# A change to a kernel

A Trainium2 kernel in raw Bass. Each change is traced through the code before it is run; then its result is given, and at the end why.

## The inputs

The reference program's inputs, by name, type and shape:

~~~text
x: float32 [384, 1024]
src: int32 [12672]
dst: int32 [12672]
edge_type_5: int32 [12672]
L0_gnn_edge_type_weights: float32 [4]
L0_gnn_wq: float32 [1024, 1024]
L0_gnn_bq: float32 [1024]
L0_gnn_wk: float32 [1024, 1024]
L0_gnn_bk: float32 [1024]
L0_gnn_wv: float32 [1024, 1024]
L0_gnn_bv: float32 [1024]
L0_gnn_wiq: float32 [1024, 1024]
L0_gnn_biq: float32 [1024]
L0_gnn_wik: float32 [1024, 1024]
L0_gnn_bik: float32 [1024]
L0_gnn_wiv: float32 [1024, 1024]
L0_gnn_biv: float32 [1024]
L0_gnn_wo: float32 [1024, 1024]
L0_gnn_bo: float32 [1024]
L0_ffn_W1: float32 [4096, 1024]
L0_ffn_b1: float32 [4096]
L0_ffn_W2: float32 [1024, 4096]
L0_ffn_b2: float32 [1024]
~~~

## The kernel

This version passes the check below. Parts that the changes do not touch are left out, as marked.

~~~python
import itertools
from contextlib import ExitStack
import concourse.bass as bass
from concourse import mybir
F32 = mybir.dt.float32
F32R = mybir.dt.float32r
BF16 = mybir.dt.bfloat16
F16 = mybir.dt.float16
I32 = mybir.dt.int32
ALU = mybir.AluOpType
ACT = mybir.ActivationFunctionType
AX = mybir.AxisListType
P = 128
N = 384
NT = N // P
D = 1024
KO = D // P
HD = 64
PAIRS = D // (2 * HD)
F = 4 * D
FT = F // P
E = 12672
CH = E // P
CPI = 16
TABLES = 5
CPT = -(-CH // TABLES)
CELL_BLOCKS = (0, 4, *range(16, CH, CPI))
COLUMNS = [t * CPT + c for c in range(CPT) for t in range(TABLES) if t * CPT + c < CH]
LOSER = float(1 << 18)
COMPARED = (range(0, 5), range(5, 11), range(11, 16))
STAGE1, STAGE2, STAGE3 = 3 * KO, 4 * KO, 4 * KO + 2 * PAIRS
HALVES = 2 * FT
G_STAGE1, G_VALUES, G_PAIRS = (1, 3, 2, 3, 2, 3, 2, 2), (2, 2, 2, 2, 2, 2, 1, 1), 4
ETYPES = 4
EPS = 1e-5
UNSET = -3.0e38
NEAREST = 2.0 ** -126
WO_BY_POOL = (3, 4, 6, 7)
WO_IN_SLOT = (1, 2, 0)
H_SCALE = 1024.0
H_SUM_MAX = 1024.0
BANK_PROJ, BANK_SCORE, BANK_TURN, BANK_PV = 0, 3, 5, (7, 6)
BANK_GSUM = 7
BANK_VALUES = (3, 4, 5, 6, 7, 2)
BANK_HID, BANK_Y = 0, 2
VALUE_PARTS = [(n, c) for n in range(NT) for c in range(2)]
H_BANKS = ((6, 7), (0, 1), (6, 7))
Y_PARTS = [(n, c) for n in range(NT) for c in range(2)]
Y_BY_POOL = ((0, 1), (1, 1))
Y_ORDER = (0, 2, 1, 4, 3, 5)
def wait(eng, sem, value):
    if not (isinstance(value, int) and value <= 0):
        eng.wait_ge(sem, value)
def gnn_ffn_kernel(nc, x, edge_rows, edge_cols, edge_w, w_slabs, biases, bo, ffn_slabs, b1, b2, out):
    ctx = ExitStack()
    early, edges, pairs = ExitStack(), ExitStack(), ExitStack()
    late = ExitStack()
    with ctx:
        def sb(name, shape, dt, scope=ctx):
            return scope.enter_context(nc.sbuf_tensor(name, shape, dt))
        def sem(name):
            return ctx.enter_context(nc.semaphore(name))
        xs = sb("xs", [P, NT, D], F32)
        raw = sb("raw", [P, 3, D], F32)
        w_hi = sb("w_hi", [P, 3, D], F32R)
        w_lo = sb("w_lo", [P, 3, D], F32R)
        hT_hi = sb("hT_hi", [P, KO, N], F32R)
        hT_lo = sb("hT_lo", [P, KO, N], F32R)
        stream = sb("stream", [P, 4, D], F32)
        bias = sb("bias", [P, 6, KO], F32)
        b1c = sb("b1c", [P, FT], F32)
# ... lines 72 to 81 left out
        hs = sb("hs", [P, 8], F32)
# ... lines 83 to 90 left out
        mask_n = sb("mask_n", [P, NT, N], F32, early)
        probs = sb("probs", [P, 6, N], F32, early)
# ... lines 93 to 96 left out
        first_table = sb("first_table", [P, NT, N], F32, edges)
# ... lines 98 to 102 left out
        zeros = sb("zeros", [P, NT, N], F32, edges)
# ... lines 104 to 106 left out
        later_n = sb("later_n", [P, CPI], F32, edges)
        cell = sb("cell", [P, CH], I32, edges)
        value = sb("value", [P, CH], F32, edges)
        table_sb = [zeros, *(sb(f"table_sb{t}", [P, NT, N], F32, edges) for t in range(2, TABLES))]
        edges.close()
        q2_hi = sb("q2_hi", [P, N], F32R, pairs)
        q2_lo = sb("q2_lo", [P, N], F32R, pairs)
# ... lines 114 to 131 left out
        act_lo = sb("act_lo", [P, 2, N], F16, late)
        late.close()
        bank = [ctx.enter_context(nc.psum_tensor(f"bank{i}", [P, 512], F32)) for i in range(8)]
        v2_of = [v2[:, :, :, 2 * h:2 * h + 2].rearrange("p n a b c -> p n a (b c)") for h in range(2)]
        key_dram = nc.dram_tensor("key_scratch", [CH * P], F32, kind="Internal").ap()
        tables = [nc.dram_tensor(f"mask_table{t}", [N * N, 1], F32, kind="Internal").ap() for t in range(TABLES)]
        key_bc = probs[:, 0:6, :].rearrange("p a b -> p (a b)")
        x_in = [sem(f"x_in{n}") for n in range(NT)]
        ew_in = sem("ew_in")
        edges_in, const_in, rows_in = sem("edges_in"), sem("const_in"), sem("rows_in")
        raw_in = [sem(f"raw_in{j}") for j in range(3)]
        key_out, key_in = sem("key_out"), sem("key_in")
        gamma_in = [sem(f"gamma_in{u}") for u in range(4)]
        consts = sem("consts")
        key_made = sem("key_made")
        pre = sem("pre")
        a_pre = sem("a_pre")
        w_hi_made, w_lo_made, slab_done = sem("w_hi_made"), sem("w_lo_made"), sem("slab_done")
# ... lines 150 to 158 left out
        keys_used, cells_made, values_made = sem("keys_used"), sem("cells_made"), sem("values_made")
        ew_made, first_made = sem("ew_made"), sem("first_made")
        first_cells = sem("first_cells")
        tables_set = sem("tables_set")
        scattered = [sem(f"scattered{t}") for t in range(TABLES)]
        table_in = [sem(f"table_in{t}") for t in range(TABLES)]
        mask_made = [sem(f"mask_made{n}") for n in range(NT)]
        scored, score_max, exped, inv_made, normed = (
            sem("scored"), sem("score_max"), sem("exped"), sem("inv_made"), sem("normed"))
# ... lines 168 to 174 left out
        b1_max, b1_all = sem("b1_max"), sem("b1_all")
# ... lines 176 to 185 left out
        def w2_ready(eng, i, j):
            if i < 2:
                eng.wait_ge(w_lo_made, STAGE2 + 2 * i + j + 1)
            else:
                eng.wait_ge(pool_lo, 2 * i + j - 2)
        @block.sync
        def _(sp):
            sp.dma_start(ew[:], edge_w.partition_broadcast(P)).then_inc(ew_in, 16)
            for n in range(NT):
                sp.dma_start(xs[:, n], x[n * P:(n + 1) * P]).then_inc(x_in[n], 16)
            sp.dma_start(rows_i[:], edge_rows).then_inc(rows_in, 16)
            sp.dma_start(raw[:, 0], w_slabs[0]).then_inc(raw_in[0], 16)
            sp.dma_start(cols_i[:], edge_cols).then_inc(edges_in, 16)
            sp.dma_start(bias[:], biases).then_inc(const_in, 16)
            sp.dma_start(raw[:, 1], w_slabs[1]).then_inc(raw_in[1], 16)
            sp.wait_ge(key_made, 1)
            sp.dma_start(key_dram.rearrange("(c p) -> c p", p=P), key_rows[:]).then_inc(key_out, 16)
            sp.wait_ge(key_out, 16)
            sp.dma_start(key_bc[:, 0:CPI * P],
                         key_dram[0:CPI * P].partition_broadcast(P)).then_inc(key_in, 16)
            sp.dma_start(raw[:, 2], w_slabs[2]).then_inc(raw_in[2], 16)
            sp.wait_ge(first_made, NT + 1)
            sp.dma_start(tables[0].rearrange("(n p m) o -> p n (m o)", n=NT, p=P), first_table[:]).then_inc(tables_set, 16)
            for t in range(1, TABLES):
                sp.dma_start(tables[t].rearrange("(n p m) o -> p n (m o)", n=NT, p=P), zeros[:]).then_inc(tables_set, 16)
            sp.dma_start(b1c[:], b1).then_inc(const_in, 16)
            def fetch_keys(b):
                n = min(CPI, CH - b * CPI)
                sp.wait_ge(keys_used, b)
                sp.dma_start(key_bc[:, 0:n * P],
                             key_dram[b * CPI * P:(b * CPI + n) * P].partition_broadcast(P)).then_inc(key_in, 16)
            def fetch_gamma(g):
                if g < 4:
                    sp.wait_ge(ln_turned, KO)
                else:
                    sp.wait_ge(gamma_done, g - 3)
                sp.dma_start(stream[:, g % 4], ffn_slabs[g]).then_inc(gamma_in[g % 4], 16)
            gammas = itertools.count()
            def fetch_slab(s):
                sp.wait_ge(w_lo_made, s - 2)
                sp.dma_start(raw[:, s % 3], w_slabs[s]).then_inc(raw_in[s % 3], 16)
            for i in range(KO):
                for j in range(3):
                    fetch_slab(3 * i + 3 + j)
                    if j < G_STAGE1[i]:
                        fetch_gamma(next(gammas))
                if 0 <= i < CH // CPI:
                    fetch_keys(i + 1)
            for k in range(KO - 1):
                if k < KO - 3:
                    fetch_slab(STAGE1 + 3 + k)
                for _ in range(G_VALUES[k]):
                    fetch_gamma(next(gammas))
            def fetch_pair(i, j):
                if i < 2:
                    sp.wait_ge(w_lo_made, STAGE2 - 2 + 2 * i + j + (i == 1))
                else:
                    w2_ready(sp, i - 1, j)
                slot = (2, 0)[j]
                sp.dma_start(raw[:, slot], w_slabs[STAGE2 + 2 * i + j]).then_inc(raw_in[slot], 16)
            for j in range(2):
                fetch_pair(0, j)
            for _ in range(G_VALUES[KO - 1]):
                fetch_gamma(next(gammas))
            sp.wait_ge(w_lo_made, STAGE2)
            sp.dma_start(raw[:, 1], w_slabs[STAGE3 + 2]).then_inc(raw_in[1], 16)
            for i in range(1, PAIRS + 1):
                for j in range(2):
                    fetch_pair(i, j)
                    for _ in range(G_PAIRS // 2):
                        fetch_gamma(next(gammas))
            for k in range(3, KO):
                slot = WO_IN_SLOT[k % 3]
                if k < 6:
                    sp.wait_ge(pool_lo, (1, 2 * PAIRS - 2, 2 * PAIRS - 1)[k - 3])
                else:
                    sp.wait_ge(wo_lo_made[k - 6], 1)
                sp.dma_start(raw[:, slot], w_slabs[STAGE3 + k]).then_inc(raw_in[slot], 16)
                if k == 4:
                    sp.wait_ge(slab_done, STAGE3)
                    sp.dma_start(bor[:], bo.partition_broadcast(P)).then_inc(bo_in, 16)
            sp.dma_start(b2r[:], b2.partition_broadcast(P)).then_inc(b2_in, 16)
            def fetch_ffn(t, u):
                for m in range(2):
                    if isinstance(t, int) and t < 2:
                        sp.wait_ge(gamma_done, HALVES)
                    else:
                        sp.wait_ge(tern_made, t * 2 + m - 3)
                    sp.dma_start(stream[:, 2 * m + u], ffn_slabs[t + m * FT]).then_inc(ffn_in[m][u], 16)
# ... lines 275 to 279 left out
            for k in Y_ORDER:
                n, c = Y_PARTS[k]
                sp.wait_ge(y_ready[k], 1)
                sp.dma_start(out[n * P:(n + 1) * P, c * 512:(c + 1) * 512],
                             xs[:, n, c * 512:(c + 1) * 512]).then_inc(out_done, 16)
            sp.wait_ge(out_done, 16 * len(Y_PARTS))
        @block.gpsimd
        def _(pool):
# ... lines 288 to 295 left out
            def step(ins):
                pcount[0] += 1
                ins.then_inc(p_pre, 1)
                pool.wait_ge(p_pre, pcount[0])
            g.memset(zeros[:], 0.0).then_inc(first_made, 1)
            step(g.memset(first_table[:], UNSET))
            pool.wait_ge(consts, 3)
            step(g.tensor_scalar(off_diag[:], ident[:], 0.0, UNSET, ALU.is_equal, ALU.mult))
            pool.wait_ge(ew_in, 16)
            pool.wait_ge(a_pre, 3)
            step(g.tensor_scalar(ew_n[:, 0], ew[:], 0.0, None, ALU.max))
            step(g.tensor_tensor(ew_n[:, 1], ew_n[:, 0], ew_s[:, 2], ALU.add))
            g.tensor_scalar(ew_n[:, 2], ew_n[:, 1], 8.0, NEAREST, ALU.mult, ALU.max).then_inc(ew_made, 1)
            pool.wait_ge(ew_made, 1)
            step(g.tensor_scalar(on_diag[:], ident[:], ew_n[:, 2, ETYPES - 1:ETYPES], None, ALU.mult))
            for n in range(NT):
                g.tensor_tensor(first_table[:, n, n * P:(n + 1) * P], on_diag[:], off_diag[:],
                                ALU.add).then_inc(first_made, 1)
            pool.wait_ge(h_made, 2 * NT)
            pool.wait_ge(w_hi_made, 1)
            g.tensor_tensor(w_lo[:, 0], raw[:, 0], w_hi[:, 0].bitcast(F32), ALU.subtract).then_inc(w_lo_made, 1)
            pool.wait_ge(edges_in, 16)
            step(g.tensor_scalar(value[:], cols_i[:, 2], 0.0, ew_n[:, 2, ETYPES - 1:ETYPES], ALU.is_equal, ALU.mult))
            for t in range(ETYPES):
                step(g.tensor_scalar(picked[:], cols_i[:, 2], float(t + 1), ew_n[:, 2, t:t + 1], ALU.is_equal, ALU.mult))
                step(g.tensor_tensor(value[:], value[:], picked[:], ALU.add))
            pool.wait_ge(tables_set, 16 * TABLES)
            for c in range(CH):
                t, n = c % TABLES, c // TABLES
                if c in CELL_BLOCKS:
                    pool.wait_ge(cells_made, CELL_BLOCKS.index(c) + 1)
                if n:
                    pool.wait_ge(scattered[t], 16 * n)
                g.indirect_dma_start(out=tables[t], out_offset=bass.IndirectOffsetOnAxis(ap=cell[:, c:c + 1], axis=0),
                                     in_=value[:, c:c + 1], in_offset=None, bounds_check=N * N - 1,
                                     oob_is_err=False).then_inc(scattered[t], 16)
            for t, dest in enumerate((mask_n, *table_sb)):
                pool.wait_ge(scattered[t], 16 * len(range(t, CH, TABLES)))
                g.dma_start(dest[:], tables[t].rearrange("(n p m) o -> p n (m o)", n=NT, p=P)).then_inc(table_in[t], 16)
            pool.wait_ge(b1_max, 1)
            g.partition_all_reduce(hs[:, 1:2], hs[:, 0:1], P, bass.bass_isa.ReduceOp.max).then_inc(b1_all, 1)
            halved = itertools.count(1)
            def split_slot(slot, loads, done):
                pool.wait_ge(raw_in[slot], 16 * loads)
                pool.wait_ge(slab_done, done)
                g.tensor_copy(w_hi[:, slot], raw[:, slot]).then_inc(pool_hi, 1)
                pool.wait_ge(pool_hi, next(halved))
                g.tensor_tensor(w_lo[:, slot], raw[:, slot], w_hi[:, slot].bitcast(F32),
                                ALU.subtract).then_inc(pool_lo, 1)
            split_slot(1, KO + 4, STAGE2)
            for i in range(2, PAIRS + 1):
                split_slot(2, KO + 3 + i, STAGE2 + 2 * i - 1)
                split_slot(0, KO + 4 + i, STAGE2 + 2 * i)
            for k in WO_BY_POOL:
                pool.wait_ge(w_hi_made, STAGE2 + 4 + k - 2)
                g.tensor_tensor(wo_lo[:, k - 3], raw[:, WO_IN_SLOT[k % 3]], wo_hi[:, k - 3].bitcast(F32),
                                ALU.subtract).then_inc(wo_lo_made[k - 3], 1)
            pool.wait_ge(bo_in, 16)
            pool.wait_ge(h_made, 2 * NT)
            for n in range(NT):
                g.tensor_tensor(xs[:, n], xs[:, n], bor[:], ALU.add).then_inc(bo_added, 1)
            pool.wait_ge(b2_in, 16)
            for n in range(NT):
                pool.wait_ge(h2_made[n], 2)
                g.tensor_tensor(xs[:, n], xs[:, n], b2r[:], ALU.add).then_inc(b2_added, 1)
            pool.wait_ge(b2_added, NT)
            for i, (n, c) in enumerate(Y_BY_POOL):
                at = slice(c * 512, (c + 1) * 512)
                pool.wait_ge(y_scaled, i + 1)
                g.tensor_tensor(xs[:, n, at], xs[:, n, at], raw[:, n, at],
                                ALU.add).then_inc(y_ready[Y_PARTS.index((n, c))], 1)
        @block.scalar
        def _(eng):
            a = nc.scalar
            count = [0]
            def step(ins):
                count[0] += 1
                ins.then_inc(a_pre, 1)
                eng.wait_ge(a_pre, count[0])
# ... lines 375 to 391 left out
            def root(k, tiles):
                eng.wait_ge(var_made, k + 1)
                a.activation(ln_s[:, 1, tiles], ln_s[:, 0, tiles], ACT.Sqrt, scale=0.25).then_inc(sd_made, 1)
            root(0, slice(0, NT))
            def split(s):
                eng.wait_ge(raw_in[s % 3], (s // 3 + 1) * 16)
                wait(eng, slab_done, s - 2)
                a.activation(w_hi[:, s % 3], raw[:, s % 3], ACT.Copy).then_inc(w_hi_made, 1)
# ... lines 400 to 407 left out
            def magnitudes():
                g = next(gammas)
                eng.wait_ge(gamma_in[g % 4], (g // 4 + 1) * 16)
                a.activation(stream[:, g % 4], stream[:, g % 4], ACT.Abs,
                             accum_out=gacc[:, g:g + 1]).then_inc(gamma_done, 1)
            eng.wait_ge(const_in, 32)
            for i in range(KO):
                for j in range(3):
                    split(3 * i + j + 2)
                    if j < G_STAGE1[i]:
                        magnitudes()
                    eng.wait_ge(slab_done, 3 * i + j + 1)
                    a.activation(qkv_hi[j][:, i], bank[BANK_PROJ + j][:, 0:N], ACT.Identity,
                                 bias=bias[:, j, i:i + 1]).then_inc(proj_hi_made, 1)
            for k in range(KO):
                split(STAGE1 + k + 2)
                for _ in range(G_VALUES[k]):
                    magnitudes()
            eng.wait_ge(slab_done, STAGE2)
            for b, (n, c) in zip(BANK_VALUES, VALUE_PARTS):
                a.activation(v2[:, n, 4 * c:4 * c + 4, 0:4:3],
                             bank[b][:].rearrange("p (a b c) -> p a b c", a=4, b=2), ACT.Copy).then_inc(v2_hi_made, 1)
            def stage2(i):
                p = i - 1
                project, attend = i < PAIRS, i > 0
                def split_out(k):
                    if i == PAIRS:
                        slot = WO_IN_SLOT[k % 3]
                        eng.wait_ge(raw_in[slot], 16 * ((KO + 5, KO + 12, KO + 13)[k % 3] + k // 6))
                        eng.wait_ge(slab_done, STAGE3)
                        a.activation(wo_hi[:, k - 3], raw[:, slot], ACT.Copy).then_inc(w_hi_made, 1)
                def split_pair(j):
                    if i == 0:
                        s, slot = STAGE2 + 2 + j, (2, 0)[j]
                        eng.wait_ge(raw_in[slot], 16 * (KO + 4 + j))
                        eng.wait_ge(slab_done, STAGE2 + 1 + j)
                        a.activation(w_hi[:, slot], raw[:, slot], ACT.Copy).then_inc(w_hi_made, 1)
                def gamma():
                    if project:
                        magnitudes()
                def exp(k):
                    if attend:
                        eng.wait_ge(score_max, p * 6 + k + 1)
                        a.activation(probs[:, k], probs[:, k], ACT.Exp, bias=sm[:, 0, k:k + 1], scale=-1.0,
                                     accum_out=sm[:, 2, k:k + 1]).then_inc(exped, 1)
                def turn(k):
                    if attend:
                        n, h = k // 2, k % 2
                        eng.wait_ge(turned_done, p * 6 + k + 1)
                        a.activation(pT_hi[h][:, :, n * P:(n + 1) * P],
                                     bank[BANK_TURN + (k + 1) % 2][:, 0:N].rearrange("p (a b) -> p a b", a=NT),
                                     ACT.Copy).then_inc(turn_hi, 1)
                def pv_move(q, h):
                    if 0 <= q < PAIRS:
                        rows, others = slice(HD * h, HD * h + HD), slice(HD * (1 - h), HD * (1 - h) + HD)
                        eng.wait_ge(pv_done, q * 2 + h + 1)
                        a.activation(pv_tail[rows], bank[BANK_PV[h]][others, 0:N], ACT.Copy).then_inc(pv_moved, 1)
                def pv_out(q, h):
                    if 0 <= q < PAIRS:
                        rows = slice(HD * h, HD * h + HD)
                        eng.wait_ge(pv_summed, q * 2 + h + 1)
                        a.activation(hT_hi[rows, q], pv_whole[rows], ACT.Copy).then_inc(pv_hi, 1)
                def project_out(j):
                    if project:
                        eng.wait_ge(slab_done, STAGE2 + 2 * i + j + 1)
                        wait(eng, scored, p * 6 + 6)
                        a.activation((q2_hi, k2_hi)[j][:], bank[BANK_PROJ + j][:, 0:N], ACT.Identity,
                                     bias=bias[:, 3 + j, i:i + 1]).then_inc(proj_hi_made, 1)
                pv_move(p - 1, 1)
                exp(0)
                pv_out(p - 1, 1)
                exp(1)
                gamma()
                split_out(3)
                exp(2)
                exp(3)
                turn(0)
                turn(1)
                gamma()
                split_out(4)
                exp(4)
                turn(2)
                project_out(0)
                split_pair(0)
                exp(5)
                split_out(5)
                turn(3)
                gamma()
                split_out(6)
                turn(4)
                turn(5)
                project_out(1)
                split_pair(1)
                gamma()
                pv_move(p, 0)
                pv_out(p, 0)
                split_out(7)
# ... lines 505 to 509 left out
            def signs(t, u, m):
                eng.wait_ge(ffn_in[m][u], (t // 2 + 1) * 16 if isinstance(t, int) else t * 8 + 16 - 8 * u)
                wait(eng, tern_made, t * 2 + m - 3)
                a.activation(sgn[:, m, u], stream[:, 2 * m + u], ACT.Sign, bias=thr[:, m:m + 1]).then_inc(sgn_made, 1)
            def ln_high(n):
                for half in range(2):
                    eng.wait_ge(ln_turned, KO + 2 * n + half + 1)
                    a.activation(h2_hi[:, half * 4:half * 4 + 4, n * P:(n + 1) * P],
                                 bank[H_BANKS[n][half]][:].rearrange("p (a b) -> p a b", a=4), ACT.Copy,
                                 scale=H_SCALE).then_inc(ln_hi, 1)
# ... lines 520 to 529 left out
            def relu(t, u):
                eng.wait_ge(hid_done, t + 1)
                wait(eng, act_lo_made, t - 1)
                a.activation(act[:, u], bank[BANK_HID + u][:, 0:N], ACT.Relu, bias=b1s[:, bass.ds(t, 1)],
                             scale=hs[:, 4:5]).then_inc(relu_done, 1)
                eng.wait_ge(relu_done, t + 1)
                wait(eng, y_step, t - 1)
                a.activation(act_hi[:, u], act[:, u], ACT.Copy).then_inc(act_hi_made, 1)
# ... lines 538 to 550 left out
        def _(dve):
            v = nc.vector
            count = [0]
            def step(ins):
                count[0] += 1
                ins.then_inc(pre, 1)
                dve.wait_ge(pre, count[0])
            def row_keys():
                dve.wait_ge(rows_in, 16)
                v.scalar_tensor_tensor(out=key_rows[:], in0=rows_i[:, 0], scalar=float(N), in1=rows_i[:, 1],
                                       op0=ALU.mult, op1=ALU.add).then_inc(key_made, 1)
            def edge_keys():
                dve.wait_ge(edges_in, 16)
                step(v.scalar_tensor_tensor(out=key_col[:], in0=cols_i[:, 0], scalar=float(N), in1=cols_i[:, 1],
                                            op0=ALU.mult, op1=ALU.add))
            def scales(k, tiles):
                v.tensor_scalar(ln_s[:, 0, tiles], mv[:, tiles, 1], EPS, None, ALU.add).then_inc(var_made, 1)
                dve.wait_ge(sd_made, k + 1)
                step(v.reciprocal(ln_s[:, 2, tiles], ln_s[:, 1, tiles]))
                step(v.tensor_tensor(ln_s[:, 3, tiles], ln_s[:, 2, tiles], ln_s[:, 0, tiles], ALU.mult))
                step(v.scalar_tensor_tensor(out=ln_s[:, 4, tiles], in0=ln_s[:, 3, tiles], scalar=0.25,
                                            in1=ln_s[:, 1, tiles], op0=ALU.mult, op1=ALU.add))
                v.reciprocal(ln_s[:, 5, tiles], ln_s[:, 4, tiles]).then_inc(scale_made, 1)
                dve.wait_ge(scale_made, k + 1)
            def normalized(h, n, half, made):
                at = slice(half * D // 2, (half + 1) * D // 2)
                v.tensor_scalar(h[:, n, at], xs[:, n, at], mv[:, n, 0:1], ln_s[:, 5, n:n + 1], ALU.subtract,
                                ALU.mult).then_inc(made, 1)
# ... lines 579 to 592 left out
            def split(s):
                dve.wait_ge(w_hi_made, s + 1)
                v.tensor_tensor(w_lo[:, s % 3], raw[:, s % 3], w_hi[:, s % 3].bitcast(F32),
                                ALU.subtract).then_inc(w_lo_made, 1)
            def compare(b, chunks):
                first, n = b * CPI, min(CPI, CH - b * CPI)
                chunks = range(chunks[0], min(chunks[-1] + 1, n))
                if not chunks:
                    return
                if chunks[0] == 0:
                    dve.wait_ge(key_in, b * 16 + 16)
                    wait(dve, cells_made, b + (b > 0))
                for c in chunks:
                    ins = v.scalar_tensor_tensor(out=key_bc[:, c * P:(c + 1) * P], in0=key_bc[:, c * P:(c + 1) * P],
                                                 scalar=key_col[:, first + c:first + c + 1], in1=later[:],
                                                 op0=ALU.is_equal, op1=ALU.mult, accum_out=later_n[:, c:c + 1])
                if chunks[-1] == n - 1 or (b == 0 and chunks[-1] == 3):
                    done = chunks[-1] + 1
                    since = 4 if b == 0 and done > 4 else 0
                    ins.then_inc(*((keys_used, 1) if done == n else (first_cells, 1)))
                    if done == n:
                        dve.wait_ge(keys_used, b + 1)
                    else:
                        dve.wait_ge(first_cells, 1)
                    at = slice(first + since, first + done)
                    v.scalar_tensor_tensor(out=cell[:, at], in0=later_n[:, since:done], scalar=LOSER, in1=key_col[:, at],
                                           op0=ALU.mult, op1=ALU.add).then_inc(cells_made, 1)
# ... lines 620 to 623 left out
            def low_of(out_ap, made, j, b):
                dve.wait_ge(proj_hi_made, made)
                return v.scalar_tensor_tensor(out=out_ap[0], in0=bank[BANK_PROJ + j][:, 0:N], scalar=b,
                                              in1=out_ap[1].bitcast(F32), op0=ALU.add, op1=ALU.subtract)
            def low_q(s):
                i, j = s // 3, s % 3
                low_of((qkv_lo[j][:, i], qkv_hi[j][:, i]), s + 1, j, bias[:, j, i:i + 1]).then_inc(proj_lo_made, 1)
# ... lines 631 to 635 left out
            for s in range(1, STAGE1):
                low_q(s - 1)
                split(s + 2)
                if s >= 3:
                    compare(s // 3, COMPARED[s % 3])
                if s == 2:
                    dve.wait_ge(const_in, 32)
                    v.tensor_reduce(hs[:, 0:1], b1c[:], AX.X, ALU.max, apply_absolute_value=True).then_inc(b1_max, 1)
            low_q(STAGE1 - 1)
            for s in range(STAGE1, STAGE2):
                split(s + 2)
            for k, (b, (n, c)) in enumerate(zip(BANK_VALUES, VALUE_PARTS)):
                dve.wait_ge(v2_hi_made, k + 1)
                v.tensor_tensor(v2[:, n, 4 * c:4 * c + 4, 1:3], bank[b][:].rearrange("p (a b c) -> p a b c", a=4, b=2),
                                v2[:, n, 4 * c:4 * c + 4, 0:4:3].bitcast(F32), ALU.subtract).then_inc(v2_lo_made, 1)
            def hidden_scale():
                dve.wait_ge(b1_all, 1)
                step(v.tensor_scalar(hs[:, 2:3], hs[:, 1:2], H_SUM_MAX, None, ALU.add))
                step(v.tensor_scalar(hsi[:, 0:1], hs[:, 2:3].bitcast(I32), 23, None, ALU.logical_shift_right))
                step(v.tensor_scalar(hsi[:, 1:2], hsi[:, 0:1], -1.0, 268.0, ALU.mult, ALU.add))
                step(v.tensor_scalar(hsi[:, 2:3], hsi[:, 0:1], 14.0, None, ALU.subtract))
                step(v.tensor_scalar(hs[:, 3:4].bitcast(I32), hsi[:, 1:2], 23, None, ALU.logical_shift_left))
                step(v.tensor_scalar(hs[:, 5:6].bitcast(I32), hsi[:, 2:3], 23, None, ALU.logical_shift_left))
                step(v.tensor_scalar(hs[:, 4:5], hs[:, 3:4], 1.0 / H_SCALE, None, ALU.mult))
                step(v.tensor_scalar(b1s[:], b1c[:], hs[:, 3:4], None, ALU.mult))
            def make_mask(n):
                for t in range(1, TABLES):
                    dve.wait_ge(table_in[t - 1], 16)
                    dve.wait_ge(table_in[t], 16)
                    ins = v.copy_predicated(mask_n[:, n], table_sb[t - 1][:, n].bitcast(I32), table_sb[t - 1][:, n])
                    if t < TABLES - 1:
                        step(ins)
                    else:
                        ins.then_inc(mask_made[n], 1)
            def stage2(i):
                p = i - 1
                project, attend = i < PAIRS, i > 0
                def mask_scores(k):
                    if attend:
                        dve.wait_ge(scored, p * 6 + k + 1)
                        if p == 0:
                            dve.wait_ge(mask_made[k // 2], 1)
                        v.tensor_tensor_reduce(probs[:, k], bank[BANK_SCORE + k % 2][:, 0:N], mask_n[:, k // 2],
                                               -0.125, 3.4e38, ALU.add, ALU.min, sm[:, 0, k:k + 1]
                                               ).then_inc(score_max, 1)
                def norm(k):
                    if attend:
                        dve.wait_ge(exped, p * 6 + k + 1)
                        v.reciprocal(sm[:, 1, k:k + 1], sm[:, 2, k:k + 1]).then_inc(inv_made, 1)
                        dve.wait_ge(inv_made, p * 6 + k + 1)
                        v.tensor_scalar(probs[:, k], probs[:, k], sm[:, 1, k:k + 1], None, ALU.mult).then_inc(normed, 1)
                def turn(k):
                    if attend:
                        n, h = k // 2, k % 2
                        at = slice(n * P, (n + 1) * P)
                        dve.wait_ge(turn_hi, p * 6 + k + 1)
                        v.tensor_tensor(pT_lo[h][:, :, at],
                                        bank[BANK_TURN + (k + 1) % 2][:, 0:N].rearrange("p (a b) -> p a b", a=NT),
                                        pT_hi[h][:, :, at].bitcast(F32), ALU.subtract).then_inc(turn_lo, 1)
                def pv_sum(q, h):
                    if 0 <= q < PAIRS:
                        rows = slice(HD * h, HD * h + HD)
                        dve.wait_ge(pv_moved, q * 2 + h + 1)
                        wait(dve, pv_lo, q * 2 + h)
                        v.scalar_tensor_tensor(out=pv_whole[rows], in0=bank[BANK_PV[h]][rows, 0:N],
                                               scalar=bias[rows, 5, q:q + 1], in1=pv_tail[rows],
                                               op0=ALU.add, op1=ALU.add).then_inc(pv_summed, 1)
                def pv_out(q, h):
                    if 0 <= q < PAIRS:
                        rows = slice(HD * h, HD * h + HD)
                        dve.wait_ge(pv_hi, q * 2 + h + 1)
                        v.tensor_tensor(hT_lo[rows, q], pv_whole[rows], hT_hi[rows, q].bitcast(F32),
                                        ALU.subtract).then_inc(pv_lo, 1)
                def project_out(j):
                    if project:
                        low_of(((q2_lo, k2_lo)[j][:], (q2_hi, k2_hi)[j][:]), STAGE1 + 2 * i + j + 1, j,
                               bias[:, 3 + j, i:i + 1]).then_inc(proj_lo_made, 1)
                def split_pair(j):
                    if i == 0:
                        slot = (2, 0)[j]
                        dve.wait_ge(w_hi_made, STAGE2 + 3 + j)
                        v.tensor_tensor(w_lo[:, slot], raw[:, slot], w_hi[:, slot].bitcast(F32),
                                        ALU.subtract).then_inc(w_lo_made, 1)
                def sum_magnitudes():
                    dve.wait_ge(gamma_done, HALVES)
                    for m in range(2):
                        ins = v.tensor_reduce(gsum[:, m:m + 1], gacc[:, m * FT:(m + 1) * FT], AX.X, ALU.add)
                    ins.then_inc(gsum_made, 1)
                def thresholds():
                    dve.wait_ge(gsum_all, 1)
                    step(v.tensor_scalar(gsum[:], bank[BANK_GSUM][:, 0:2], 1.0 / (F * D), None, ALU.mult))
                    v.tensor_scalar(thr[:], gsum[:], EPS, 0.5, ALU.add, ALU.mult).then_inc(gsum_all, 1)
# ... lines 728 to 760 left out
                if i == PAIRS:
                    pv_sum(p, 1)
                    pv_out(p, 1)
            stage2(0)
            for n in range(NT):
                make_mask(n)
            for i in range(1, PAIRS + 1):
                stage2(i)
            hidden_scale()
            def ternary(t, u, m):
                dve.wait_ge(sgn_made, t * 2 + m + 1)
                if m == 0:
                    wait(dve, hid_done, t - 1)
                else:
                    wait(dve, y_step, t - 1)
                v.scalar_tensor_tensor(out=tern[:, m, u], in0=stream[:, 2 * m + u], scalar=thr[:, m:m + 1],
                                       in1=sgn[:, m, u], op0=ALU.is_gt, op1=ALU.min).then_inc(tern_made, 1)
            def residual(k):
                n, c = Y_PARTS[k]
                at = slice(c * 512, (c + 1) * 512)
                dve.wait_ge(bo_added, n + 1)
                dve.wait_ge(o_done, k + 1)
                v.tensor_tensor(xs[:, n, at], xs[:, n, at], bank[k][:], ALU.add).then_inc(x_added, 1)
            def statistics(k):
                n, c = Y_PARTS[k]
                dve.wait_ge(x_added, k + 1)
                return v.bn_stats(stats[:, n, c], xs[:, n, c * 512:(c + 1) * 512])
            def ln_low(n):
                for half in range(2):
                    at = (slice(None), slice(half * 4, half * 4 + 4), slice(n * P, (n + 1) * P))
                    dve.wait_ge(ln_hi, KO + 2 * n + half + 1)
                    v.scalar_tensor_tensor(out=h2_lo[at], in0=bank[H_BANKS[n][half]][:].rearrange(
                        "p (a b) -> p a b", a=4), scalar=H_SCALE, in1=h2_hi[at],
                        op0=ALU.mult, op1=ALU.subtract).then_inc(ln_lo, 1)
# ... lines 795 to 819 left out
            def act_low(t, u):
                dve.wait_ge(act_hi_made, t + 1)
                v.tensor_tensor(act_lo[:, u], act[:, u], act_hi[:, u], ALU.subtract).then_inc(act_lo_made, 1)
# ... lines 823 to 848 left out
            def passes(outp, l_hi, l_lo, r_hi, r_lo, first, last):
                t_.matmul(outp, l_hi, r_hi, start=first, stop=False)
                t_.matmul(outp, l_hi, r_lo, start=False, stop=False)
                return t_.matmul(outp, l_lo, r_hi, start=False, stop=last)
            def project(j, slot, r_hi, r_lo, kos):
                for ko in kos:
                    w = slice(ko * P, (ko + 1) * P)
                    ins = passes(bank[BANK_PROJ + j][:, 0:N], w_hi[:, slot, w], w_lo[:, slot, w], r_hi[:, ko], r_lo[:, ko],
                                 ko == 0, ko == KO - 1)
                if kos[-1] == KO - 1:
                    ins.then_inc(slab_done, 1)
# ... lines 860 to 872 left out
            def project1(i, j):
                wait(pe, proj_lo_made, i * 3 + j - 2)
                pe.wait_ge(w_lo_made, i * 3 + j + 1)
                project(j, j, hT_hi, hT_lo, range(KO))
# ... lines 877 to 919 left out
                def proj(part):
                    j, kos = part // 3, ((0, 1, 2), (3, 4, 5), (6, 7))[part % 3]
                    if do_project:
                        if part % 3 == 0:
                            pe.wait_ge(proj_lo_made, STAGE1 + (2 * i - 1 + j if i else 0))
                            w2_ready(pe, i, j)
                        project(j, (2, 0)[j], qkv_hi[j], qkv_lo[j], kos)
                    else:
                        for y in range(3):
                            out_part(y, (part,))
# ... lines 930 to 946 left out
                def turn(k):
                    if not attend:
                        return
                    pe.wait_ge(normed, p * 6 + k + 1)
                    if k == 0:
                        wait(pe, pv_summed, p * 2)
                    else:
                        wait(pe, turn_lo, p * 6 + k - 1)
                    for n in range(NT):
                        ins = t_.transpose(bank[BANK_TURN + (k + 1) % 2][:, n * P:(n + 1) * P],
                                           probs[:, k, n * P:(n + 1) * P], ident[:])
                    ins.then_inc(turned_done, 1)
# ... lines 959 to 998 left out
            def turn_tile(n):
                for half in range(2):
                    pe.wait_ge(h2_made[n], half + 1)
                    if n == 2:
                        pe.wait_ge(ln_lo, KO + half + 1)
                    for k in range(4):
                        ko = half * 4 + k
                        ins = t_.transpose(bank[H_BANKS[n][half]][:, k * P:(k + 1) * P], raw[:, n, ko * P:(ko + 1) * P],
                                           ident[:])
                    ins.then_inc(ln_turned, 1)
            def hidden(t, u, nodes_from=0, nodes_to=N, kos=range(KO)):
                pe.wait_ge(tern_made, t * 2 + 1)
                wait(pe, relu_done, t - 1)
                at = slice(nodes_from, nodes_to)
                for ko in kos:
                    for part, h in enumerate((h2_hi, h2_lo)):
                        ins = t_.matmul(bank[BANK_HID + u][:, at], tern[:, 0, u, ko * P:(ko + 1) * P], h[:, ko, at],
                                        start=(ko == 0 and part == 0), stop=(ko == KO - 1 and part == 1))
                if nodes_to == N and kos[-1] == KO - 1:
                    ins.then_inc(hid_done, 1)
# ... lines 1019 to 1058 left out
def kernel(x, src, dst, edge_type_5, L0_gnn_edge_type_weights, L0_gnn_wq, L0_gnn_bq, L0_gnn_wk, L0_gnn_bk,
# ... lines 1060 to 1064 left out
    def slabs(w):
        w = np.asarray(w)
        o, i = w.shape
        return w.reshape(o // P, P, i // P, P).transpose(0, 3, 2, 1).reshape(o // P, P, i)
    def turns(*ws):
        s = np.stack([slabs(w) for w in ws], axis=1)
        return s.reshape(-1, P, D)
    def columns(a):
        return np.ascontiguousarray(np.asarray(a).reshape(-1, P).T)
    w_slabs = np.concatenate([turns(L0_gnn_wq, L0_gnn_wk, L0_gnn_wv),
                              np.asarray(L0_gnn_wiv).T.reshape(KO, P, D), turns(L0_gnn_wiq, L0_gnn_wik),
                              np.asarray(L0_gnn_wo).T.reshape(KO, P, D)[[1, 2, 0, 3, 4, 5, 6, 7]]])
    def chunks(a):
        return np.asarray(a).reshape(CH, P)[COLUMNS]
# ... lines 1079 to 1091 left out
    args = [nc.dram_tensor(k, v.shape, mybir.dt.from_np(v.dtype), kind="ExternalInput").ap() for k, v in arrays.items()]
    out = nc.dram_tensor("out", (N, D), F32, kind="ExternalOutput").ap()
# ... lines 1094 to 1097 left out
~~~

## The check

Each version is built for the chip and then run in the instruction-level simulator with its race detector on. The run must end, and the outputs must be finite and agree with the reference within bounds. A version can fail by a data race, a semaphore race, a deadlock, NaN or inf, wrong values, a read of memory that it has not written, or a refusal by the build. The simulator fills memory that was never written with NaN and refuses most reads of bytes that still belong to an earlier tile.

## Change 1, to the kernel above

~~~diff
--- before.py
+++ after.py
@@ -21,16 +21,17 @@
 FT = F // P
 E = 12672
 CH = E // P
-CPI = 16
+CPI = 8
+BLOCKS = -(-CH // CPI)
 TABLES = 5
 CPT = -(-CH // TABLES)
-CELL_BLOCKS = (0, 4, *range(16, CH, CPI))
+CELL_BLOCKS = (0, 4, *range(CPI, CH, CPI))
 COLUMNS = [t * CPT + c for c in range(CPT) for t in range(TABLES) if t * CPT + c < CH]
 LOSER = float(1 << 18)
-COMPARED = (range(0, 5), range(5, 11), range(11, 16))
+COMPARED = (range(0, 3), range(3, 6), range(6, 8))
 STAGE1, STAGE2, STAGE3 = 3 * KO, 4 * KO, 4 * KO + 2 * PAIRS
 HALVES = 2 * FT
-G_STAGE1, G_VALUES, G_PAIRS = (1, 3, 2, 3, 2, 3, 2, 2), (2, 2, 2, 2, 2, 2, 1, 1), 4
+G_STAGE1, G_VALUES, G_PAIRS = (2, 3, 3, 3, 3, 3, 3, 3), (2, 1, 2, 1, 2, 1, 2, 1), (4, 4, 4, 4, 4, 3, 3, 3)
 ETYPES = 4
 EPS = 1e-5
 UNSET = -3.0e38
@@ -135,12 +136,13 @@
         v2_of = [v2[:, :, :, 2 * h:2 * h + 2].rearrange("p n a b c -> p n a (b c)") for h in range(2)]
         key_dram = nc.dram_tensor("key_scratch", [CH * P], F32, kind="Internal").ap()
         tables = [nc.dram_tensor(f"mask_table{t}", [N * N, 1], F32, kind="Internal").ap() for t in range(TABLES)]
-        key_bc = probs[:, 0:6, :].rearrange("p a b -> p (a b)")
+        flat_probs = probs[:, 0:6, :].rearrange("p a b -> p (a b)")
+        key_bc = [flat_probs[:, u * CPI * P:(u + 1) * CPI * P] for u in range(2)]
         x_in = [sem(f"x_in{n}") for n in range(NT)]
         ew_in = sem("ew_in")
         edges_in, const_in, rows_in = sem("edges_in"), sem("const_in"), sem("rows_in")
         raw_in = [sem(f"raw_in{j}") for j in range(3)]
-        key_out, key_in = sem("key_out"), sem("key_in")
+        key_out, key_in = sem("key_out"), [sem(f"key_in{u}") for u in range(2)]
         gamma_in = [sem(f"gamma_in{u}") for u in range(4)]
         consts = sem("consts")
         key_made = sem("key_made")
@@ -159,9 +161,9 @@
         keys_used, cells_made, values_made = sem("keys_used"), sem("cells_made"), sem("values_made")
         ew_made, first_made = sem("ew_made"), sem("first_made")
         first_cells = sem("first_cells")
-        tables_set = sem("tables_set")
+        tables_set = [sem(f"tables_set{t}") for t in range(TABLES)]
         scattered = [sem(f"scattered{t}") for t in range(TABLES)]
-        table_in = [sem(f"table_in{t}") for t in range(TABLES)]
+        table_in = [sem(f"table_in{n}") for n in range(NT)]
         mask_made = [sem(f"mask_made{n}") for n in range(NT)]
         scored, score_max, exped, inv_made, normed = (
             sem("scored"), sem("score_max"), sem("exped"), sem("inv_made"), sem("normed"))
@@ -200,20 +202,24 @@
             sp.dma_start(raw[:, 1], w_slabs[1]).then_inc(raw_in[1], 16)
             sp.wait_ge(key_made, 1)
             sp.dma_start(key_dram.rearrange("(c p) -> c p", p=P), key_rows[:]).then_inc(key_out, 16)
-            sp.wait_ge(key_out, 16)
-            sp.dma_start(key_bc[:, 0:CPI * P],
-                         key_dram[0:CPI * P].partition_broadcast(P)).then_inc(key_in, 16)
-            sp.dma_start(raw[:, 2], w_slabs[2]).then_inc(raw_in[2], 16)
-            sp.wait_ge(first_made, NT + 1)
-            sp.dma_start(tables[0].rearrange("(n p m) o -> p n (m o)", n=NT, p=P), first_table[:]).then_inc(tables_set, 16)
-            for t in range(1, TABLES):
-                sp.dma_start(tables[t].rearrange("(n p m) o -> p n (m o)", n=NT, p=P), zeros[:]).then_inc(tables_set, 16)
-            sp.dma_start(b1c[:], b1).then_inc(const_in, 16)
+            def set_table(t):
+                sp.dma_start(tables[t].rearrange("(n p m) o -> p n (m o)", n=NT, p=P),
+                             (zeros if t else first_table)[:]).then_inc(tables_set[t], 16)
             def fetch_keys(b):
                 n = min(CPI, CH - b * CPI)
-                sp.wait_ge(keys_used, b)
-                sp.dma_start(key_bc[:, 0:n * P],
-                             key_dram[b * CPI * P:(b * CPI + n) * P].partition_broadcast(P)).then_inc(key_in, 16)
+                wait(sp, keys_used, b - 1)
+                sp.dma_start(key_bc[b % 2][:, 0:n * P],
+                             key_dram[b * CPI * P:(b * CPI + n) * P].partition_broadcast(P)).then_inc(key_in[b % 2], 16)
+            sp.wait_ge(first_made, NT + 1)
+            for t in range(2):
+                set_table(t)
+            sp.wait_ge(key_out, 16)
+            fetch_keys(0)
+            sp.dma_start(raw[:, 2], w_slabs[2]).then_inc(raw_in[2], 16)
+            for t in range(2, TABLES):
+                set_table(t)
+            fetch_keys(1)
+            sp.dma_start(b1c[:], b1).then_inc(const_in, 16)
             def fetch_gamma(g):
                 if g < 4:
                     sp.wait_ge(ln_turned, KO)
@@ -229,9 +235,10 @@
                     fetch_slab(3 * i + 3 + j)
                     if j < G_STAGE1[i]:
                         fetch_gamma(next(gammas))
-                if 0 <= i < CH // CPI:
-                    fetch_keys(i + 1)
+                fetch_keys(i + 2)
             for k in range(KO - 1):
+                if k % 2 == 0 and KO + 2 + k // 2 < BLOCKS:
+                    fetch_keys(KO + 2 + k // 2)
                 if k < KO - 3:
                     fetch_slab(STAGE1 + 3 + k)
                 for _ in range(G_VALUES[k]):
@@ -252,8 +259,16 @@
             for i in range(1, PAIRS + 1):
                 for j in range(2):
                     fetch_pair(i, j)
-                    for _ in range(G_PAIRS // 2):
-                        fetch_gamma(next(gammas))
+                    if i <= PAIRS:
+                        for _ in range((G_PAIRS[i - 1] + 1 - j) // 2):
+                            fetch_gamma(next(gammas))
+                if i == 1:
+                    for n in range(NT):
+                        for t in (TABLES - 1, *range(TABLES - 1)):
+                            sp.wait_ge(scattered[t], 16 * len(range(t, CH, TABLES)))
+                            sp.dma_start((mask_n, *table_sb)[t][:, n],
+                                         tables[t][n * P * N:(n + 1) * P * N].rearrange("(p m) o -> p (m o)", p=P)
+                                         ).then_inc(table_in[n], 16)
             for k in range(3, KO):
                 slot = WO_IN_SLOT[k % 3]
                 if k < 6:
@@ -319,21 +334,17 @@
             for t in range(ETYPES):
                 step(g.tensor_scalar(picked[:], cols_i[:, 2], float(t + 1), ew_n[:, 2, t:t + 1], ALU.is_equal, ALU.mult))
                 step(g.tensor_tensor(value[:], value[:], picked[:], ALU.add))
-            pool.wait_ge(tables_set, 16 * TABLES)
             for c in range(CH):
                 t, n = c % TABLES, c // TABLES
                 if c in CELL_BLOCKS:
                     pool.wait_ge(cells_made, CELL_BLOCKS.index(c) + 1)
                 if n:
                     pool.wait_ge(scattered[t], 16 * n)
+                else:
+                    pool.wait_ge(tables_set[t], 16)
                 g.indirect_dma_start(out=tables[t], out_offset=bass.IndirectOffsetOnAxis(ap=cell[:, c:c + 1], axis=0),
                                      in_=value[:, c:c + 1], in_offset=None, bounds_check=N * N - 1,
                                      oob_is_err=False).then_inc(scattered[t], 16)
-            for t, dest in enumerate((mask_n, *table_sb)):
-                pool.wait_ge(scattered[t], 16 * len(range(t, CH, TABLES)))
-                g.dma_start(dest[:], tables[t].rearrange("(n p m) o -> p n (m o)", n=NT, p=P)).then_inc(table_in[t], 16)
-            pool.wait_ge(b1_max, 1)
-            g.partition_all_reduce(hs[:, 1:2], hs[:, 0:1], P, bass.bass_isa.ReduceOp.max).then_inc(b1_all, 1)
             halved = itertools.count(1)
             def split_slot(slot, loads, done):
                 pool.wait_ge(raw_in[slot], 16 * loads)
@@ -346,6 +357,9 @@
             for i in range(2, PAIRS + 1):
                 split_slot(2, KO + 3 + i, STAGE2 + 2 * i - 1)
                 split_slot(0, KO + 4 + i, STAGE2 + 2 * i)
+                if i == 4:
+                    pool.wait_ge(b1_max, 1)
+                    g.partition_all_reduce(hs[:, 1:2], hs[:, 0:1], P, bass.bass_isa.ReduceOp.max).then_inc(b1_all, 1)
             for k in WO_BY_POOL:
                 pool.wait_ge(w_hi_made, STAGE2 + 4 + k - 2)
                 g.tensor_tensor(wo_lo[:, k - 3], raw[:, WO_IN_SLOT[k % 3]], wo_hi[:, k - 3].bitcast(F32),
@@ -442,8 +456,8 @@
                         eng.wait_ge(raw_in[slot], 16 * (KO + 4 + j))
                         eng.wait_ge(slab_done, STAGE2 + 1 + j)
                         a.activation(w_hi[:, slot], raw[:, slot], ACT.Copy).then_inc(w_hi_made, 1)
-                def gamma():
-                    if project:
+                def gamma(k):
+                    if project and k < G_PAIRS[i]:
                         magnitudes()
                 def exp(k):
                     if attend:
@@ -477,13 +491,13 @@
                 exp(0)
                 pv_out(p - 1, 1)
                 exp(1)
-                gamma()
+                gamma(0)
                 split_out(3)
                 exp(2)
                 exp(3)
                 turn(0)
                 turn(1)
-                gamma()
+                gamma(1)
                 split_out(4)
                 exp(4)
                 turn(2)
@@ -492,13 +506,13 @@
                 exp(5)
                 split_out(5)
                 turn(3)
-                gamma()
+                gamma(2)
                 split_out(6)
                 turn(4)
                 turn(5)
                 project_out(1)
                 split_pair(1)
-                gamma()
+                gamma(3)
                 pv_move(p, 0)
                 pv_out(p, 0)
                 split_out(7)
@@ -595,15 +609,15 @@
                 v.tensor_tensor(w_lo[:, s % 3], raw[:, s % 3], w_hi[:, s % 3].bitcast(F32),
                                 ALU.subtract).then_inc(w_lo_made, 1)
             def compare(b, chunks):
-                first, n = b * CPI, min(CPI, CH - b * CPI)
+                first, n, keys = b * CPI, min(CPI, CH - b * CPI), key_bc[b % 2]
                 chunks = range(chunks[0], min(chunks[-1] + 1, n))
                 if not chunks:
                     return
                 if chunks[0] == 0:
-                    dve.wait_ge(key_in, b * 16 + 16)
+                    dve.wait_ge(key_in[b % 2], b // 2 * 16 + 16)
                     wait(dve, cells_made, b + (b > 0))
                 for c in chunks:
-                    ins = v.scalar_tensor_tensor(out=key_bc[:, c * P:(c + 1) * P], in0=key_bc[:, c * P:(c + 1) * P],
+                    ins = v.scalar_tensor_tensor(out=keys[:, c * P:(c + 1) * P], in0=keys[:, c * P:(c + 1) * P],
                                                  scalar=key_col[:, first + c:first + c + 1], in1=later[:],
                                                  op0=ALU.is_equal, op1=ALU.mult, accum_out=later_n[:, c:c + 1])
                 if chunks[-1] == n - 1 or (b == 0 and chunks[-1] == 3):
@@ -636,14 +650,18 @@
             for s in range(1, STAGE1):
                 low_q(s - 1)
                 split(s + 2)
-                if s >= 3:
-                    compare(s // 3, COMPARED[s % 3])
+                if s == 1:
+                    compare(1, COMPARED[0])
+                compare(s // 3 + 1, COMPARED[s % 3])
                 if s == 2:
                     dve.wait_ge(const_in, 32)
                     v.tensor_reduce(hs[:, 0:1], b1c[:], AX.X, ALU.max, apply_absolute_value=True).then_inc(b1_max, 1)
             low_q(STAGE1 - 1)
             for s in range(STAGE1, STAGE2):
                 split(s + 2)
+                k = s - STAGE1
+                if KO + 1 + k // 2 < BLOCKS:
+                    compare(KO + 1 + k // 2, (range(0, 4), range(4, CPI))[k % 2])
             for k, (b, (n, c)) in enumerate(zip(BANK_VALUES, VALUE_PARTS)):
                 dve.wait_ge(v2_hi_made, k + 1)
                 v.tensor_tensor(v2[:, n, 4 * c:4 * c + 4, 1:3], bank[b][:].rearrange("p (a b c) -> p a b c", a=4, b=2),
@@ -659,9 +677,8 @@
                 step(v.tensor_scalar(hs[:, 4:5], hs[:, 3:4], 1.0 / H_SCALE, None, ALU.mult))
                 step(v.tensor_scalar(b1s[:], b1c[:], hs[:, 3:4], None, ALU.mult))
             def make_mask(n):
+                dve.wait_ge(table_in[n], 16 * TABLES)
                 for t in range(1, TABLES):
-                    dve.wait_ge(table_in[t - 1], 16)
-                    dve.wait_ge(table_in[t], 16)
                     ins = v.copy_predicated(mask_n[:, n], table_sb[t - 1][:, n].bitcast(I32), table_sb[t - 1][:, n])
                     if t < TABLES - 1:
                         step(ins)
@@ -672,9 +689,11 @@
                 project, attend = i < PAIRS, i > 0
                 def mask_scores(k):
                     if attend:
+                        if p == 0:
+                            if k % 2 == 0:
+                                make_mask(k // 2)
+                            dve.wait_ge(mask_made[k // 2], 1)
                         dve.wait_ge(scored, p * 6 + k + 1)
-                        if p == 0:
-                            dve.wait_ge(mask_made[k // 2], 1)
                         v.tensor_tensor_reduce(probs[:, k], bank[BANK_SCORE + k % 2][:, 0:N], mask_n[:, k // 2],
                                                -0.125, 3.4e38, ALU.add, ALU.min, sm[:, 0, k:k + 1]
                                                ).then_inc(score_max, 1)
@@ -761,10 +780,7 @@
                 if i == PAIRS:
                     pv_sum(p, 1)
                     pv_out(p, 1)
-            stage2(0)
-            for n in range(NT):
-                make_mask(n)
-            for i in range(1, PAIRS + 1):
+            for i in range(PAIRS + 1):
                 stage2(i)
             hidden_scale()
             def ternary(t, u, m):
~~~

### Trace

1. Diff inventory, in order.
- Constants: CPI 16→8, BLOCKS=13, CELL_BLOCKS, COMPARED, the G_* counts.
- `key_bc` becomes two halves of `probs`, and `key_in` two semaphores.
- `tables_set` is split per table. `table_in` is now per node tile n.
- SP: table presets 0 and 1 move ahead of keys, and `fetch_keys` runs two blocks ahead.
- Mask loads move from Pool to SP, as 15 DMAs at i == 1.
- Pool: waits `tables_set[t]` per table; the all-reduce moves to i == 4.
- ACT: `gamma(k)` follows G_PAIRS[i].
- DVE: `compare` runs one block ahead and continues into the value stage; `make_mask` moves into `mask_scores` of pair 0.

2. Block counts. CH = 99 and BLOCKS = 13; block 12 has 3 chunks. Blocks 1 to 8 run at s = 1..23: s=1 does 0–2 and 3–5 of block 1, s=2 does 6–7, and s=21..23 do block 8. Stage values do blocks 9,9,10,10,11,11,12,12. For block 12, `range(0, 4)` is clipped to 0..2 and finishes the block; `range(4, CPI)` is empty and returns. Block 0 starts in lines left out. With its usual cut at 4, `cells_made` reaches 2+12 = 14. CELL_BLOCKS is (0,4,8,...,96), 14 entries, so c=96 waits 14. This closes.

3. Are key buffers reused too early? Two halves take 2·8·128 = 2048 of 2304 floats. `fetch_keys(2)` waits `keys_used` 1 and writes half 0 after block 0. `fetch_keys(9)` waits 8. Blocks 10, 11 and 12 are fetched at k=0,2,4, and 13 is skipped. DVE waits `key_in[b %2]` at 16, 16, 32, 32, ...; b+2 is issued only after `keys_used` b+1, so increments of two DMAs cannot mix. Safe.

4. Can SP and DVE block each other? For b from 2 to 9, block b begins at s=3(b-1). Its fetch follows `fetch_slab(3b-1)`, which needs `w_lo_made` 3b-3, made at s=3b-6. For i from 1 on, `fetch_keys(i+2)` needs block i, finished at s=3i-1, before `w_lo_made` 3i+3, already awaited. At startup the keys now wait for `first_made` 4, which needs `consts` and `a_pre`. Their producers are left out, so nothing more can be said there.

5. Gamma counts: 23 + 12 + 29 = 64 = HALVES. For G=4, SP fetches 2 and 2; for G=3, `(3+1)//2`=2 and `3//2`=1. ACT takes the same number in each stage. At i=5, `gamma(2)` needs SP past `fetch_pair(6,1)`, hence `pool_lo` 9 and slab_done STAGE2+10, already awaited by ACT at i=4. No cycle.

6. Presets and scatters. Table t's first scatter waits `tables_set[t]`; later ones wait `scattered[t]` 16n. Totals are 20,20,20,20,19. `zeros` is also the landing buffer for table 1. Could the load overwrite it while presets 2 and 3 still read? SP first waits `scattered[4]` 304; Pool issued those scatters after its waits on all five presets. Closed by `pool.wait_ge(tables_set[t], 16)`.

7. Mask loads. For each n, five DMAs add 80 to `table_in[n]`, and DVE waits `16 * TABLES`, the full count. Loading n+1 touches bytes disjoint from mask n. SP stalls for the scatters, which need cells made before DVE's stage2(0), so no cycle. `b1_max` comes from s=2 and `b1_all` is used only after all pairs.

8. The later make_mask lengthens the life of `table_sb`. Who else owns those bytes? `edges.close()` precedes `q2_hi = sb(..., pairs)`, so pair buffers are laid over first_table, zeros and table_sb. Earlier, all three masks were issued before DVE entered stage2(1), so nothing that depends on pair 0's scores could run before them. Now make_mask(1) happens at k=2 and make_mask(2) at k=4.

9. Do the pair buffers reach the tables? Bytes per partition: xs, raw, w_hi, w_lo, hT_hi, hT_lo are 6·12288 = 73728; stream 16384; bias and b1c 320; the three qkv hi/lo pairs 73728; mask_n and probs 13824. Total 177984. Usable SBUF is about 208 KiB, by the Trainium skill's SBUF page, leaving about 35,000 bytes. Edges need at least 5·4608 = 23040. The four q2/k2 take 6144, pT_hi and pT_lo 18432, pv_whole and pv_tail 3072: 27648 together. Both groups at once need 50688, so sharing is required unless a hidden alias elsewhere exists. `v2` (24576 bytes) fits the dead value projections, consistent with ACT awaiting STAGE2 before writing it. The exact declarations of pT are left out; the overlap is strongly indicated rather than printed.

10. Is a pT write ordered after the last table read? ACT's printed order is exp(0), exp(1), exp(2), exp(3), turn(0), turn(1), then exp(4). turn(0) waits only `turned_done`, PE's transpose waits `normed` 1, and normed 1 needs score_max 1, which now needs only mask 0. Nothing in this chain names `mask_made[2]` or `table_in[2]`. ACT can write pT_hi[0] and pT_hi[1] before DVE reads `table_sb[...][:, 2]`. A hidden DVE order with mask_scores(4) ahead of norm(0) would close this; that part of stage2 is left out. ACT's order, with two turns before exp(4), points the other way.

11. Other DVE checks. make_mask's copy chain uses `step` between copies, and the last one increments `mask_made[n]`, which is awaited. `scored` is awaited afterwards. PE needs nothing from these masks except through score_max. No hang follows.

12. Weighing. Counts, double buffering and full DMA waits close. The riskiest point is the shortened barrier: table_sb tiles 1 and 2 stay live in stage2(1), over memory that pT buffers most likely share, with no printed wait between. The forecast is a data race between ACT or DVE pT writes and table loads or mask reads, moderated by the unseen layout and DVE order.

Verdict before the run: it fails with a data race (chance of passing: 45 in 100).

### Result

The version read memory that it had not written, or went out of bounds.

~~~text
RuntimeError: Attempt to read data for sbuf tensor zeros (id: 46) accessed memory that's potentially conflicting with
  - pT_hi0 (line 61, 
~~~

## Trying a fix

Steps 8 and 10 found it: the refused read of `zeros`, which is `table_sb[0]`, fits `make_mask(1)` or `make_mask(2)`, with those bytes already taken by `pT_hi0`. The message is cut after "line 61". All masks must precede `score_max` 1, which only `mask_scores(0)` can guarantee.

~~~diff
--- before.py
+++ after.py
@@ -691,6 +691,7 @@
                     if attend:
                         if p == 0:
-                            if k % 2 == 0:
-                                make_mask(k // 2)
+                            if k == 0:
+                                for n in range(NT):
+                                    make_mask(n)
                             dve.wait_ge(mask_made[k // 2], 1)
                         dve.wait_ge(scored, p * 6 + k + 1)
~~~

All three masks are now read before DVE raises `score_max` 1, and `exped`, `normed`, `turned_done` and each pT write follow from it. `table_in[2]` also orders the last loads first. SP issues all 15 loads without needing a pair 0 score, so no cycle appears. The counts and the space total stay. What remains is a second fault in left-out lines or the shifted gamma and Pool order. Chance of passing: 82 in 100.

The patched version passed the check.

The pass bears out the cure; the patched version was not run on a chip. It orders more than the printed lines need. "`make_mask(1)` or `make_mask(2)`" is too wide: `exp(3)` already puts mask 1 before `turn(0)`. "All masks must precede `score_max` 1, which only `mask_scores(0)` can guarantee" is false: `make_mask(2)` at k = 2, or all three calls before `stage2(1)`, would also do. Masks 1 and 2 are now made before `mask_scores(0)` ends, not at k = 2 and k = 4.

## Why change 1 failed

The check refuses most reads of bytes that now belong to another tile. The passing kernel met this rule by running all three `make_mask(n)` calls before `stage2(1)`.

In the failing version ACT passes `exp(2)` and `exp(3)` before `turn(0)`. They need `score_max` 4, so masks 0 and 1 are complete. Only `make_mask(2)`, at k = 4, is left unordered by the printed lines. The declaration of `pT_hi0` and the DVE order that puts `norm(0)` ahead of `mask_scores(4)` are in left-out lines; they are inferred from the refusal and the pass.

A chip would likely be harmed too (not run): no printed wait keeps the reads for mask 2 ahead of the `pT_hi` writes, so mask 2 could take softmax weights.

The trace in hindsight. Steps 8 to 10 reached the real overlay and missing order. The verdict in step 12, "a data race between ACT or DVE pT writes and table loads or mask reads", chose the wrong class. It did not test the check's own rule on bytes held by another tile. The scope lines `edges.close()` and `q2_hi = sb(..., pairs)` allowed two names over the same bytes, where a `zeros` read after a `pT_hi` write meets that rule.

Step 12 is also wrong that tile 1 stays exposed to `pT` writes. Step 10 listed `exp(2)` and `exp(3)` before `turn(0)`, and `eng.wait_ge(score_max, p * 6 + k + 1)` there forces mask 1 to be finished. Only tile 2 is open, so the patched version moves mask 1 further forward than this fault asks. The byte totals of step 9 (177984, 50688) and the counts of steps 2 and 5 recount correctly.

To carry over. When work is moved later past a phase boundary, list the closed-scope buffers it still reads and find the waits and engine order that keep each new owner's first write behind the last use. Where two names share those bytes, expect an ownership refusal as well as a race.
